# A change to a kernel

A Trainium2 kernel in raw Bass. Each change is traced through the code before it is run; then its result is given, and at the end why.

## The inputs

From the reference program:

~~~python
kernel_name = 'mk_seq_postln_d1_jaxref_r4_c9e7ab'
_drawn_inputs = setup_inputs
def setup_inputs(seed: int=0):
    np.random.seed(seed)
    _w = jnp.asarray
    def _L0_attn_setup():
        import jax, jax.numpy as jnp
        import numpy as np
        B, T, D_MODEL, D_STATE = (8, 512, 256, 64)
        key = jax.random.key(seed)
        ks = jax.random.split(key, 11)
        def lecun(k, shape):
            fan_in = shape[0]
            return jax.random.normal(k, shape, jnp.float32) / jnp.sqrt(jnp.float32(fan_in))
        return {'x': jax.random.normal(ks[0], (B, T, D_MODEL), jnp.float32), 'W_in': lecun(ks[1], (D_MODEL, D_STATE)), 'b_in': jnp.zeros((D_STATE,), jnp.float32), 'W_gate': lecun(ks[2], (D_MODEL, D_MODEL)), 'b_gate': jnp.zeros((D_MODEL,), jnp.float32), 'A': lecun(ks[3], (D_STATE, D_STATE)), 'Bm': lecun(ks[4], (D_STATE, D_STATE)), 'C': lecun(ks[5], (D_MODEL, D_STATE)), 'D': lecun(ks[6], (D_MODEL, D_STATE)), 'W_out': lecun(ks[7], (D_MODEL, D_MODEL)), 'b_out': jnp.zeros((D_MODEL,), jnp.float32)}
    _L0_attn_in = _L0_attn_setup()
    def _L0_ffn_setup():
        import jax, jax.numpy as jnp
        import numpy as np
        def _binarize(w):
            alpha = jax.lax.stop_gradient(jnp.mean(jnp.abs(w), axis=1, keepdims=True))
            bw = alpha * jnp.sign(w)
            return w + jax.lax.stop_gradient(bw - w)
        key = jax.random.key(seed)
        k1, k2, k3, k4, k5 = jax.random.split(key, 5)
        D, H = (256, 1024)
        x = jax.random.normal(k1, (64, 196, D), dtype=jnp.float32)
        w1 = jax.random.normal(k2, (H, D), dtype=jnp.float32) * 0.02
        b1 = jax.random.normal(k3, (H,), dtype=jnp.float32) * 0.02
        w2 = jax.random.normal(k4, (D, H), dtype=jnp.float32) * 0.02
        b2 = jax.random.normal(k5, (D,), dtype=jnp.float32) * 0.02
        return {'x': x, 'w1': w1, 'b1': b1, 'w2': w2, 'b2': b2}
    _L0_ffn_in = _L0_ffn_setup()
    _d = {'L0_attn_x': _L0_attn_in['x'], 'L0_attn_W_in': _L0_attn_in['W_in'], 'L0_attn_b_in': _L0_attn_in['b_in'], 'L0_attn_W_gate': _L0_attn_in['W_gate'], 'L0_attn_b_gate': _L0_attn_in['b_gate'], 'L0_attn_A': _L0_attn_in['A'], 'L0_attn_Bm': _L0_attn_in['Bm'], 'L0_attn_C': _L0_attn_in['C'], 'L0_attn_D': _L0_attn_in['D'], 'L0_attn_W_out': _L0_attn_in['W_out'], 'L0_attn_b_out': _L0_attn_in['b_out'], 'L0_ffn_w1': _L0_ffn_in['w1'], 'L0_ffn_b1': _L0_ffn_in['b1'], 'L0_ffn_w2': _L0_ffn_in['w2'], 'L0_ffn_b2': _L0_ffn_in['b2']}
    _x0 = _d['L0_attn_x']
    _d['L0_attn_x'] = jax.random.normal(jax.random.fold_in(jax.random.key(seed), 1), (2, 4096, 256), dtype=_x0.dtype)
    del _x0
    return _d
def setup_inputs(seed=0):
    import zlib
    import numpy as np
    out = dict(_drawn_inputs(seed))
    spreads = {'L0_attn_b_in': (0.0, 0.52), 'L0_attn_b_gate': (0.0, 0.727), 'L0_attn_b_out': (0.0, 0.1)}
    factors = {'L0_ffn_b1': 8.0, 'L0_ffn_b2': 2.923}
    for name, (base, spread) in spreads.items():
        noise = np.random.default_rng([zlib.crc32(name.encode()), seed]).standard_normal(out[name].shape)
        drawn = base * np.exp(spread * noise) if base else spread * noise
        out[name] = jnp.asarray(drawn.astype(out[name].dtype))
    for name, factor in factors.items():
        out[name] = (out[name] * factor).astype(out[name].dtype)
    return out
~~~

## The kernel

This version passes the check below. Parts that the changes do not touch are left out, as marked.

~~~python
from contextlib import ExitStack
import concourse.bass as bass
from concourse import mybir
F32 = mybir.dt.float32
F16 = mybir.dt.float16
F32R = mybir.dt.float32r
I32 = mybir.dt.int32
ALU = mybir.AluOpType
ACT = mybir.ActivationFunctionType
AX = mybir.AxisListType
P = 128
STEPS = 4
RING = 3
WARM = 40
LN_EPS = 1e-5
GUESS_TOLERANCE = 2.0 ** -18
X_SCALE = 1024.0
TOP = 2.0 ** 14
EXPONENT_BITS = 0x7F800000
def gated_rnn_ffn(nc, x, W_in, b_in, W_gate, b_gate, A, Bm, C, D, W_out, b_out, w1, b1, w2, b2, out):
    BATCH, T, DM = x.shape
    NS = A.shape[0]
    H = w1.shape[0]
    KD = DM // P
    HC = H // P
    CHUNKS = P // BATCH
    L = T // CHUNKS
    NB = L // STEPS
    N = STEPS * P
    T0 = L - WARM
    B0 = T0 // STEPS
    PREP = 10
    WHOLE_U = 3
    BEFORE = 5
    IN_PARTS = NB - 2
    GATE_ORDER = (9, 12, 15, 2, 5, 0, 1, 6, 7, 8, 3, 4, 10, 11, 13, 14)
    FIRST_Y = (WARM + 11 * STEPS + 2, WARM + 12 * STEPS + 2)
    FIRST_OUT = WARM + L - 7
    assert NS == 64 and KD == 2 and L % STEPS == 0 and T0 % STEPS == 0 and N == 512 and HC == 8
    assert B0 % 2 == 0 and NB % 2 == 0 and sorted(GATE_ORDER) == list(range(NB))
    assert all(GATE_ORDER[p] == (B0 + WHOLE_U + RING * p) % NB for p in range(BEFORE))
    def turned_at(t):
        return divmod(t + 2 * STEPS, STEPS)
    def pieces_at(t):
        if t < WHOLE_U * STEPS or t in FIRST_Y or FIRST_OUT <= t < FIRST_OUT + STEPS:
            return 0
        return 1 if turned_at(t)[0] < NB + 1 and t < NB * STEPS - 7 else 2 if t < NB * STEPS - STEPS else 3
    def pieces_before(t):
        return sum(pieces_at(i) for i in range(t))
    def gate_half_done(g):
        return next((t for t in range(WARM + L) if pieces_before(t + 1) >= 6 * g + 6), WARM + L)
    x_rows = x.rearrange("b (c s) d -> (b c) s d", s=L)
    out_rows = out.rearrange("b (c s) d -> (b c) s d", s=L)
    with ExitStack() as ctx:
        def sb(name, shape, dt=F32):
            return ctx.enter_context(nc.sbuf_tensor(name, shape, dt))
        def sem(name):
            return ctx.enter_context(nc.semaphore(name))
        xT = sb("xT", [P, NB, KD, N])
        with nc.sbuf_tensor("gT_parts", [P, NB, KD, N], F32R) as gT_parts:
            pass
        gT = sb("gT", [P, NB, KD, N])
        hu = sb("hu", [P, L + 1, P])
        with nc.sbuf_tensor("w_in", [P, KD, P], F32) as w_in:
            pass
        cd_lo = sb("cd_lo", [P, DM], F32R)
        w_gate = sb("w_gate", [P, KD, DM])
        w_out_hi = sb("w_out_hi", [P, KD, DM], F32R)
        w_out_lo = sb("w_out_lo", [P, KD, DM], F32R)
        w_rec = sb("w_rec", [P, P])
        with nc.sbuf_tensor("w_pack", [P, KD, P], F32R) as w_pack:
            pass
        cd_hi = sb("cd_hi", [P, DM], F32R)
        w1s = sb("w1s", [P, HC, KD, P], F16)
        w2s = sb("w2s", [P, KD, HC, P], F16)
        b_in_col = sb("b_in_col", [P, 1])
        b_gate_col = sb("b_gate_col", [P, KD])
        b1_col = sb("b1_col", [P, HC])
        alpha1 = sb("alpha1", [P, HC])
        alpha2 = sb("alpha2", [P, KD])
        alpha2_row = sb("alpha2_row", [P, DM])
        half_b_out = sb("half_b_out", [P, DM])
        b2_row = sb("b2_row", [P, DM])
        ident = sb("ident", [P, P])
        small = sb("small", [P, 32])
        neg_half = sb("neg_half", [P, STEPS])
        neg_one = sb("neg_one", [P, STEPS])
        eps = sb("eps", [P, STEPS])
        flag_i = sb("flag_i", [1, 1], I32)
        with nc.sbuf_tensor("xg_hi", [P, 2, KD, N], F32R) as xg_hi, nc.sbuf_tensor("xg_lo", [P, 2, KD, N], F32R) as xg_lo:
            pass
        x_load = sb("x_load", [P, STEPS, DM])
        hu_hi = sb("hu_hi", [P, STEPS, P], F32R)
        hu_lo = sb("hu_lo", [P, STEPS, P], F32R)
        ys_hi = sb("ys_hi", [P, KD, N], F32R)
        ys_lo = sb("ys_lo", [P, KD, N], F32R)
        x1_rows = sb("x1_rows", [P, STEPS, DM])
        with nc.sbuf_tensor("w_gate_hi", [P, KD, DM], F32R) as w_gate_hi, \
                nc.sbuf_tensor("w_gate_lo", [P, KD, DM], F32R) as w_gate_lo:
            pass
        hid = sb("hid", [P, 3, 2, N], F16)
        stats = sb("stats", [P, 2, STEPS, 6])
        moments = sb("moments", [P, 2, STEPS, 2])
        rstd1 = sb("rstd1", [P, STEPS])
        rstd2 = sb("rstd2", [P, NB, STEPS])
        shift2 = sb("shift2", [P, NB, STEPS])
        bank = [ctx.enter_context(nc.psum_tensor(f"bank{i}", [P, N], F32)) for i in range(8)]
        s_win = sem("w_in_in")
        s_bin = sem("b_in_in")
        s_wrec = sem("recurrence_weights_in")
        s_wb = sem("gate_weights_in")
        s_wc = sem("late_weights_in")
        s_w12 = sem("ffn_weights_in")
        s_x0 = [sem(f"first_step_in{i}") for i in range(STEPS)]
        s_xin = [sem(f"x_block_in{i}") for i in range(RING)]
        s_const = sem("constants_ready")
        s_ident = sem("identity_steps")
        s_zero = sem("zero_tile_ready")
        s_h0 = sem("initial_state_ready")
        s_xt = sem("x_transposed")
        s_xtr = sem("xT_ready")
        s_umm = sem("u_product")
        s_u = sem("u_ready")
        s_scan = sem("scan_product")
        s_h = sem("state_ready")
        s_wgs = sem("w_gate_parts_ready")
        s_xgh = [sem(f"gate_x_hi_ready{i}") for i in range(2)]
        s_xgl = [sem(f"gate_x_parts_ready{i}") for i in range(2)]
        s_gmm = sem("gate_product")
        s_g = sem("gate_ready")
        s_cmp = sem("compare_steps")
        s_cnt = sem("mismatches_counted")
        s_flag = sem("flag_ready")
        s_rscan = sem("repair_product")
        s_rh = sem("repair_state")
        s_done = sem("states_final")
        s_prep = sem("prep_chain")
        s_sgn = sem("signs_ready")
        s_cdp = sem("cd_transposed")
        s_cd = sem("cd_ready")
        s_xph = sem("x_high_part_ready")
        s_xpl = sem("x_low_part_ready")
        s_wp = sem("w_in_parts_ready")
        s_uc = sem("u_rest_copied")
        s_wt = sem("sign_weights_turned")
        s_mt = sem("bound_transposed")
        s_m1 = sem("bound_reduced")
        s_mb = sem("bound_broadcast")
        s_a2p = sem("alpha2_broadcast")
        s_dg = sem("alpha2_diagonal")
        s_scale = sem("scales_ready")
        s_hb = sem("half_bias_ready")
        s_again = sem("products_after_repair")
        s_redo = sem("first_block_after_repair")
        s_huhi = sem("hu_hi_ready")
        s_hulo = sem("hu_lo_ready")
        s_ymm = sem("y_product")
        s_yd = sem("y_less_x_ready")
        s_t = sem("gated_y_ready")
        s_ys = sem("ys_ready")
        s_yhi = sem("ys_hi_ready")
        s_ylo = sem("ys_lo_ready")
        s_wsplit = sem("w_out_parts_ready")
        s_omm = sem("out_product")
        s_xl = sem("x_reloaded")
        s_xb = sem("x_plus_bias_ready")
        s_sum1 = sem("first_sum_ready")
        s_sp1 = sem("first_spread_ready")
        s_v1 = sem("first_moments_ready")
        s_e1 = sem("first_variance_with_eps")
        s_rs1 = sem("first_rstd_ready")
        s_sp2 = sem("second_spread_ready")
        s_v2 = sem("second_moments_ready")
        s_e2 = sem("second_norm_steps")
        s_rs2 = sem("second_scale_and_shift_ready")
        s_x1 = sem("x1_ready")
        s_x1t = sem("x1_transposed")
        s_xhi = sem("x1_hi_ready")
        s_xlo = sem("x1_lo_ready")
        s_x1c = sem("x1_rows_copied")
        s_xtd = sem("x1_parts_turned")
        s_x1b = sem("residual_ready")
        s_f1 = sem("hidden_product")
        s_gelu = sem("gelu_ready")
        s_hhi = sem("hidden_hi_ready")
        s_hlo = sem("hidden_lo_ready")
        s_f2 = sem("ffn_product")
        s_f2_first = sem("last_ffn_product_first_pair")
        s_scaled = sem("ffn_scaled")
        s_r2 = sem("ffn_residual_ready")
        s_or = sem("out_ready")
        s_or_pool = sem("out_ready_by_gpsimd")
        s_or_last = sem("last_out_ready")
        s_last_sum = sem("last_sum_ready")
        s_last_root = sem("last_roots")
        s_last_shift = sem("last_shift_ready")
        s_st = sem("out_stored")
        y0_hu_hi, y0_hu_lo = (gT_parts[:, 10, i].rearrange("p (s r) -> p s r", r=P) for i in range(2))
        y0_stage = gT[:, 11]
        y0_hi = gT_parts[:, 13]
        y0_lo = gT_parts[:, 14]
        redo_stage = x1_rows[:, :, :].rearrange("p s d -> p (s d)").rearrange("p (k n) -> p k n", k=KD)
        ident16 = hid[:, 2, 1, 0:P]
        zeros = hid[:, 0, 0, :]
        def xrow_buf(slot):
            return gT[:, 6 + slot].rearrange("p k n -> p (k n)").rearrange("p (s d) -> p s d", d=DM)
        def parts_of(o):
            place, other = divmod(o - WHOLE_U, RING)
            if other:
                return xg_hi[:, 1], xg_lo[:, 1]
            return (gT_parts[:, 0], gT_parts[:, 1]) if place % 2 else (xg_hi[:, 0], xg_lo[:, 0])
        u_rest = hid[:, 2, 0, :].bitcast(F32)
        def pair_of(which):
            return bank[which][:, :].rearrange("p (e d) -> p e d", d=DM)
        def rows_of(buf, n):
            return buf[:, n].rearrange("p k n -> p (k n)").rearrange("p (s d) -> p s d", d=DM)
# ... lines 217 to 240 left out
        HALVES = (slice(0, NS), slice(NS, P))
        PAIRS = ((0, 1), (2, 3))
        HIDDEN_BANKS = (3, 4, 5)
        TURNED = 2
        def beside(n, half):
            return hu[HALVES[half], bass.ds(n * STEPS + (1 - half), STEPS), :]
        def y_bank(n, m):
            return bank[2 + m if n < 2 else 2]
        def out_bank(n, pair):
            return bank[(4 if n == 0 else 6) + pair]
        def due(b):
            return 0 <= b < NB
# ... lines 253 to 275 left out
            def load_x(b):
                sp.wait_ge(s_sum1, b * 2)
                sp.dma_start(x_load[:, :, :], x_rows[:, b * STEPS:(b + 1) * STEPS, :]).then_inc(s_xl, 16)
            def turn(b, pair):
                sp.wait_ge(s_xlo, b * 2 + pair + 1)
                sp.dma_start(x1T[:, b, pair].rearrange("p h s k r -> p (h s k) r"),
                             x1_parts[:, b, pair].rearrange("p h c -> p (h c)"), transpose=True).then_inc(s_xtd, 16)
            def store(b):
                sp.wait_ge(s_or, b + 1)
                sp.dma_start(out_rows[:, b * STEPS:(b + 1) * STEPS, :], rows_of(gT, b)).then_inc(s_st, 16)
# ... lines 286 to 303 left out
        def _(pool):
# ... lines 305 to 328 left out
            pool.tensor_tensor(w_pack[:, :, 0:NS], w_in[:, :, NS:P], w_pack[:, :, NS:P].bitcast(F32),
                               ALU.subtract).then_inc(s_wp, 1)
            pool.wait_ge(s_wb, 32)
            pool.wait_ge(s_umm, 1)
            pool.tensor_copy(w_gate_hi[:, :, :], w_gate[:, :, :]).then_inc(s_wgs, 1)
            pool.wait_ge(s_wgs, 1)
            pool.tensor_tensor(w_gate_lo[:, :, :], w_gate[:, :, :], w_gate_hi[:, :, :].bitcast(F32),
                               ALU.subtract).then_inc(s_wgs, 1)
            for o in range(WHOLE_U, NB):
                high, low = parts_of(o)
                j = (B0 + o) % NB
                for half in range(2):
                    at = slice(half * (N // 2), (half + 1) * (N // 2))
                    pool.wait_ge(s_xph, (o - WHOLE_U) * 2 + half + 1)
                    pool.tensor_tensor(low[:, :, at], xT[:, j, :, at], high[:, :, at].bitcast(F32),
                                       ALU.subtract).then_inc(s_xpl, 1)
            def hu_low(b, half):
                pool.wait_ge(s_huhi, b * 2 + half + 1)
                high, low = (hu_hi, hu_lo) if b > 0 else (y0_hu_hi, y0_hu_lo)
                pool.tensor_tensor(low[HALVES[half], :, :], beside(b, half), high[HALVES[half], :, :].bitcast(F32),
                                   ALU.subtract).then_inc(s_hulo, 1)
                pool.wait_ge(s_hulo, b * 2 + half + 1)
            def mix(b, m):
                pool.wait_ge(s_t, b * KD + m + 1)
                pool.tensor_tensor(gT[:, b, m, :], gT[:, b, m, :], xT[:, b, m, :], ALU.add).then_inc(s_ys, 1)
            def ys_low(b, m):
                pool.wait_ge(s_yhi, b * KD + m + 1)
                whole, high, low = (gT[:, b], ys_hi, ys_lo) if b > 0 else (y0_stage, y0_hi, y0_lo)
                pool.tensor_tensor(low[:, m, :], whole[:, m, :], high[:, m, :].bitcast(F32),
                                   ALU.subtract).then_inc(s_ylo, 1)
            def add_bias(b):
                pool.wait_ge(s_xl, b * 16 + 16)
                pool.tensor_tensor(x_load[:, :, :], x_load[:, :, :],
                                   half_b_out[:, None, :].broadcast_to([P, STEPS, DM]), ALU.add).then_inc(s_xb, 1)
            def residual(b):
                if b < TURNED:
                    pool.wait_ge(s_x1, b * 2 + 2)
                else:
                    pool.wait_ge(s_x1c, (b - TURNED + 1) * 2)
                    pool.wait_ge(s_xtd, (b - TURNED + 1) * 32)
                pool.tensor_tensor(rows_of(gT, b), x1_rows[:, :, :],
                                   b2_row[:, None, :].broadcast_to([P, STEPS, DM]), ALU.add).then_inc(s_x1b, 1)
            def first_rstd(b, pair):
                tiles = slice(2 * pair, 2 * pair + 2)
                pool.wait_ge(s_v1, b * 2 + pair + 1)
                pool.tensor_tensor(rstd1[:, tiles], moments[:, 0, tiles, 1], eps[:, tiles], ALU.add).then_inc(s_e1, 1)
                pool.wait_ge(s_e1, b * 2 + pair + 1)
                pool.tensor_tensor(rstd1[:, tiles], rstd1[:, tiles], neg_half[:, tiles], ALU.pow).then_inc(s_rs1, 1)
            def second_rstd(b, tiles, moments_done, steps_done):
                pool.wait_ge(s_v2, moments_done)
                pool.tensor_tensor(rstd2[:, b, tiles], moments[:, 1, tiles, 1], eps[:, tiles], ALU.add)
                pool.tensor_tensor(shift2[:, b, tiles], moments[:, 1, tiles, 0], neg_one[:, tiles],
                                   ALU.mult).then_inc(s_e2, 1)
                pool.wait_ge(s_e2, steps_done + 1)
                pool.tensor_tensor(rstd2[:, b, tiles], rstd2[:, b, tiles], neg_half[:, tiles], ALU.pow).then_inc(s_e2, 1)
                pool.wait_ge(s_e2, steps_done + 2)
                pool.tensor_tensor(shift2[:, b, tiles], shift2[:, b, tiles], rstd2[:, b, tiles],
                                   ALU.mult).then_inc(s_rs2, 1)
            ALL_TILES = slice(0, STEPS)
# ... lines 388 to 409 left out
            def gate_x_low(place):
                pool.wait_ge(s_xgh[0], (place - BEFORE - 1) // 2 + 1)
                for k in range(KD):
                    pool.tensor_tensor(xg_lo[:, 0, k, :], xT[:, GATE_ORDER[place], k, :], xg_hi[:, 0, k, :].bitcast(F32),
                                       ALU.subtract).then_inc(s_xgl[0], 1)
            for place in (6, 8, 10):
                gate_x_low(place)
# ... lines 417 to 472 left out
        def _(act):
# ... lines 474 to 495 left out
            def u_copy(o, half):
                act.wait_ge(s_umm, o * 2 + half + 1)
                act.wait_ge(s_u, o * 2 + half)
                nc.scalar.activation(u_rest[NS:P, :], bank[4 + half][0:NS, 0:N // 2], ACT.Copy).then_inc(s_uc, 1)
            def sign_quarter(which, quarter):
                stage, sign = ((w1_stage, w1_sgn), (w2_stage, w2_sgn))[which]
                at = slice(quarter * 2, quarter * 2 + 2) if which == 0 else slice(None)
                cols = slice(None) if which == 0 else slice(quarter * (H // 4), (quarter + 1) * (H // 4))
                if quarter == 0:
                    act.wait_ge(s_w12, 32)
                done = nc.scalar.activation(sign[:, at, cols], stage[:, at, cols], ACT.Sign)
                if quarter == 3:
                    done.then_inc(s_sgn, 1)
            SIGN_STEPS = (28, 32, 34, 38, 40, 44, 46, 50)
# ... lines 510 to 540 left out
            def ys_high(b, m):
                act.wait_ge(s_ys, b * KD + m + 1)
                if m == 0 and b > 0:
                    act.wait_ge(s_omm, b * 2)
                nc.scalar.activation(ys_hi[:, m, :], gT[:, b, m, :], ACT.Copy).then_inc(s_yhi, 1)
            def x1_hi(b, pair):
                if b < TURNED:
                    act.wait_ge(s_x1t, b * 2 + pair + 1)
                    high = x1T[:, b, pair, 0].rearrange("p s k r -> p (s k r)")
                else:
                    act.wait_ge(s_x1, b * 2 + pair + 1)
                    high = x1_parts[:, b, pair, 0]
                nc.scalar.activation(high, bank[6 + pair][:, :], ACT.Copy, scale=X_SCALE).then_inc(s_xhi, 1)
            def x1_copy(b, pair):
                act.wait_ge(s_xlo, b * 2 + pair + 1)
                act.wait_ge(s_x1b, b)
                nc.scalar.activation(x1_rows[:, 2 * pair:2 * pair + 2, :], pair_of(6 + pair), ACT.Copy).then_inc(s_x1c, 1)
            def hu_high(b, half):
                if half == 0 and b > 1:
                    act.wait_ge(s_ymm, b * KD)
                elif half == 0:
                    act.wait_ge(s_gmm, IN_PARTS * KD)
                nc.scalar.activation(hu_hi[HALVES[half], :, :], beside(b, half), ACT.Copy).then_inc(s_huhi, 1)
            def hidden_gelu(b, c):
                which = HIDDEN_BANKS[c % 3]
                act.wait_ge(s_f1, b * HC + c + 1)
                nc.scalar.activation(bank[which][:, :], bank[which][:, :], ACT.Gelu, bias=b1_col[:, c:c + 1],
                                     scale=alpha1[:, c:c + 1]).then_inc(s_gelu, 1)
            def hidden_hi(b, c):
                act.wait_ge(s_gelu, b * HC + c + 1)
                if b > 0 or c >= 3:
                    act.wait_ge(s_f2, b * HC + c - 2 if c >= 3 else b * HC + (-1, 0, -2)[c])
                nc.scalar.activation(hid[:, c % 3, 0, :], bank[HIDDEN_BANKS[c % 3]][:, :], ACT.Copy,
                                     scale=hid_scale[:, 0:1]).then_inc(s_hhi, 1)
            def second_norm(b, t):
                act.wait_ge(s_rs2, b + 1)
                done = nc.scalar.activation(rows_of(gT, b)[:, t, :], rows_of(gT, b)[:, t, :], ACT.Identity,
                                            bias=shift2[:, b, t:t + 1], scale=rstd2[:, b, t:t + 1])
                if t == STEPS - 1:
                    done.then_inc(s_or, 1)
# ... lines 581 to 687 left out
        def _(pe):
            def transpose_step(o, s):
                if s % 2 == 0 and o > 0:
                    pe.wait_ge(s_xtr, (o - 1) * 2 + s // 2 + 1)
                if s == 0 and o > 0:
                    pe.wait_ge(s_xin[o % RING], 16 * (o // RING + (1 if o % RING else 0)))
                for k in range(KD):
                    at = (s % 2 * KD + k) * P
                    done = nc.tensor.transpose(bank[s // 2][:, at:at + P], xrow_buf(o % RING)[:, s, k * P:(k + 1) * P],
                                               ident[:, :])
                done.then_inc(s_xt, 1)
            def u_whole(o, half):
                j = (B0 + o) % NB
                pe.wait_ge(s_xtr, o * 2 + half + 1)
                for k in range(KD):
                    done = nc.tensor.matmul(bank[4 + half][:, 0:N // 2], w_in[:, k, :],
                                            xT[:, j, k, half * (N // 2):(half + 1) * (N // 2)],
                                            start=(k == 0), stop=(k == KD - 1))
                done.then_inc(s_umm, 1)
            def u_part(o, half, part):
                pe.wait_ge((s_xph, s_xpl)[part], (o - WHOLE_U) * 2 + half + 1)
                for k in range(KD):
                    done = nc.tensor.matmul(bank[4 + half][:, 0:N // 2], w_pack[:, k, :],
                                            parts_of(o)[part][:, k, half * (N // 2):(half + 1) * (N // 2)],
                                            start=(part == 0 and k == 0), stop=(part == 1 and k == KD - 1))
                if part == 1:
                    done.then_inc(s_umm, 1)
            def scan_step(t, parity, done_sem):
                nc.tensor.matmul(bank[6 + parity][:, 0:P], w_rec[:, :], hu[:, t, :],
                                 start=True, stop=True).then_inc(done_sem, 1)
            def keep_warm(products, cols):
                for i in range(products):
                    nc.tensor.matmul(bank[7][:, 0:cols], zeros[:, 0:P], zeros[:, 0:cols], start=True, stop=True)
# ... lines 721 to 733 left out
            def gate_product(place, m, k):
                if k == 0:
                    pe.wait_ge(s_g, place * KD - KD + m + 1)
                done = nc.tensor.matmul(bank[m][:, :], w_gate[:, k, m * P:(m + 1) * P], xT[:, GATE_ORDER[place], k, :],
                                        start=(k == 0), stop=(k == KD - 1))
                if k == KD - 1:
                    done.then_inc(s_gmm, 1)
# ... lines 741 to 760 left out
            def y_of(n, m, done_sem):
                cols = slice(m * P, (m + 1) * P)
                high, low = (hu_hi, hu_lo) if n > 0 or done_sem is s_again else (y0_hu_hi, y0_hu_lo)
                parts = ((cd_hi, high), (cd_lo, high), (cd_hi, low))
                for i, (w, rows) in enumerate(parts):
                    done = nc.tensor.matmul(y_bank(n, m)[:, :], w[:, cols], rows[:, :, :].rearrange("p s r -> p (s r)"),
                                            start=(i == 0), stop=(i == len(parts) - 1))
                done.then_inc(done_sem, 1)
            def y_products(n, m):
                if n == 0:
                    pe.wait_ge(s_prep, 10)
                pe.wait_ge(s_hulo, n * 2 + 2)
                if n > 1 or (n == 1 and m == 0):
                    pe.wait_ge(s_t, n * KD + m)
                y_of(n, m, s_ymm)
            def out_of(n, tile, done_sem=None):
                pair, e = divmod(tile, 2)
                rows = slice(tile * P, (tile + 1) * P)
                high, low = (ys_hi, ys_lo) if n > 0 or done_sem is s_again else (y0_hi, y0_lo)
                parts = [(ys, w, k) for k in range(KD)
                         for ys, w in ((high[:, k, rows], w_out_hi), (high[:, k, rows], w_out_lo),
                                       (low[:, k, rows], w_out_hi))]
                for i, (ys, w, k) in enumerate(parts):
                    done = nc.tensor.matmul(out_bank(n, pair)[:, e * DM:(e + 1) * DM], ys, w[:, k, :],
                                            start=(i == 0), stop=(i == len(parts) - 1))
                if e == 1:
                    done.then_inc(s_omm if done_sem is None else done_sem, 1)
            def out_products(n, pair):
                pe.wait_ge(s_ylo, n * KD + KD)
                if n <= TURNED:
                    pe.wait_ge(s_xlo, n * 2 - 1 + pair)
                else:
                    pe.wait_ge(s_x1c, (n - TURNED) * 2 - 1 + pair)
                for tile in PAIRS[pair]:
                    out_of(n, tile)
# ... lines 796 to 864 left out
            def gate_half(place, m):
                for k in range(KD):
                    gate_product(place, m, k)
# ... lines 868 to 875 left out
            with pe.If(differ):
                with pe.Fori(0, CHUNKS) as r:
                    with pe.Fori(0, L // 2) as j:
                        for s in range(2):
                            pe.wait_ge(s_rh, r * (L + 1) + j * 2 + s + 1)
                            scan_step(j * 2 + s, s, s_rscan)
                pe.wait_ge(s_redo, 2)
                for m in range(KD):
                    y_of(0, m, s_again)
                pe.wait_ge(s_redo, 2 + 5 * KD)
                for tile in range(STEPS):
                    out_of(0, tile, s_again)
            def x1_transposes(n, pair):
                pe.wait_ge(s_x1, n * 2 + pair + 1)
                for e in range(2):
                    for k in range(KD):
                        at = (e * KD + k) * P
                        done = nc.tensor.transpose(bank[6 + pair][:, at:at + P],
                                                   x1_rows[:, 2 * pair + e, k * P:(k + 1) * P], ident[:, :])
                done.then_inc(s_x1t, 1)
# ... lines 896 to 967 left out
            out_products(1, 1)
            hidden(0, 2)
            ffn_out(0, 0)
            hidden(0, 3)
            ffn_out(0, 1)
            hidden(0, 4)
            x1_transposes(1, 0)
            y_products(3, 0)
            hidden(0, 5)
            ffn_out(0, 2)
            ffn_out(0, 3)
            hidden(0, 6)
            x1_transposes(1, 1)
            out_products(2, 0)
            hidden(0, 7)
            ffn_out(0, 4)
            for n in range(1, NB - 1):
                iteration(n)
            hidden(NB - 1, 0)
            ffn_out(NB - 2, 5)
            hidden(NB - 1, 1)
            ffn_out(NB - 2, 6)
            ffn_out(NB - 2, 7)
            hidden(NB - 1, 2)
            hidden(NB - 1, 3)
            hidden(NB - 1, 4)
            ffn_out(NB - 1, 0)
            ffn_out(NB - 1, 1)
            hidden(NB - 1, 5)
            ffn_out(NB - 1, 2)
            hidden(NB - 1, 6)
            ffn_out(NB - 1, 3)
            hidden(NB - 1, 7)
            for c in range(4, HC):
                ffn_out(NB - 1, c)
        @block.vector
        def _(dve):
            def x_out(o, half):
                j = (B0 + o) % NB
                dve.wait_ge(s_xt, o * STEPS + half * 2 + 2)
                at = half * (N // 2)
                nc.vector.tensor_copy(xT[:, j, :, at:at + N // 2].rearrange("p k (s r) -> p s k r", r=P),
                                      bank[half][:, :].rearrange("p (s k r) -> p s k r", s=2, k=KD)).then_inc(s_xtr, 1)
            def x_high(o, half):
                j = (B0 + o) % NB
                place, other = divmod(o - WHOLE_U, RING)
                dve.wait_ge(s_xtr, o * 2 + half + 1)
                if other == 0 and place > 1 and half == 0:
                    dve.wait_ge(s_gmm, (place - 1) * KD)
                at = slice(half * (N // 2), (half + 1) * (N // 2))
                nc.vector.tensor_copy(parts_of(o)[0][:, :, at], xT[:, j, :, at]).then_inc(s_xph, 1)
            def u_out(o, half):
                j = (B0 + o) % NB
                steps = hu[NS:P, j * STEPS + half * 2:j * STEPS + half * 2 + 2, :].rearrange("p s r -> p (s r)")
                product = bank[4 + half][NS:P, 0:N // 2]
                if o < WHOLE_U:
                    dve.wait_ge(s_umm, o * 2 + half + 1)
                    nc.vector.tensor_scalar(steps, product, b_in_col[NS:P, :], None, ALU.add).then_inc(s_u, 1)
                else:
                    dve.wait_ge(s_uc, (o - WHOLE_U) * 2 + half + 1)
                    nc.vector.scalar_tensor_tensor(out=steps, in0=product, scalar=b_in_col[NS:P, :], in1=u_rest[NS:P, :],
                                                   op0=ALU.add, op1=ALU.add).then_inc(s_u, 1)
            def gate_x_hi(place):
                slot = place % 2
                if place > BEFORE:
                    dve.wait_ge(s_gmm, (place - 1) * KD)
                nc.vector.tensor_copy(xg_hi[:, slot, :, :], xT[:, GATE_ORDER[place], :, :]).then_inc(s_xgh[slot], 1)
            def gate_x_lo(place):
                dve.wait_ge(s_xgh[1], (place - BEFORE) // 2 + 1)
                nc.vector.tensor_tensor(xg_lo[:, 1, :, :], xT[:, GATE_ORDER[place], :, :], xg_hi[:, 1, :, :].bitcast(F32),
                                        ALU.subtract).then_inc(s_xgl[1], KD)
            x_out(0, 0)
            dve.wait_ge(s_bin, 16)
            u_out(0, 0)
            x_out(0, 1)
            u_out(0, 1)
            x_out(1, 0)
            x_out(1, 1)
            u_out(1, 0)
            x_out(2, 0)
            u_out(1, 1)
            x_out(2, 1)
            x_out(3, 0)
            u_out(2, 0)
            x_high(3, 0)
            x_out(3, 1)
            u_out(2, 1)
            x_high(3, 1)
            for o in range(2, NB - 1):
                if o >= WHOLE_U:
                    u_out(o, 1)
                    x_out(o + 1, 1)
                    x_high(o + 1, 1)
                if o + 2 < NB:
                    x_out(o + 2, 0)
                u_out(o + 1, 0)
                if o + 2 < NB:
                    x_high(o + 2, 0)
            gate_x_hi(5)
            u_out(NB - 1, 1)
            gate_x_lo(5)
            dve.wait_ge(s_w12, 32)
            nc.vector.tensor_reduce(alpha1[:, :], w1_stage, AX.X, ALU.add, apply_absolute_value=True)
            gate_x_hi(6)
            nc.vector.tensor_reduce(alpha2[:, :], w2_stage, AX.X, ALU.add, apply_absolute_value=True).then_inc(s_prep, 1)
            gate_x_hi(7)
            gate_x_lo(7)
            dve.wait_ge(s_prep, 1)
            dve.wait_ge(s_wc, 96)
            nc.vector.tensor_copy(w_out_hi[:, :, :], w_out_stage).then_inc(s_wsplit, 1)
            dve.wait_ge(s_wsplit, 1)
            nc.vector.tensor_tensor(w_out_lo[:, :, :], w_out_stage, w_out_hi[:, :, :].bitcast(F32),
                                    ALU.subtract).then_inc(s_wsplit, 1)
            dve.wait_ge(s_wsplit, 2)
            nc.vector.memset(ones, 1.0)
            gate_x_hi(8)
            dve.wait_ge(s_const, 3)
            for k in range(KD):
                nc.vector.tensor_scalar(diag[:, k, :], ident[:, :], alpha2[:, k:k + 1], 1.0 / H, ALU.mult,
                                        ALU.mult).then_inc(s_dg, 1)
            nc.vector.scalar_tensor_tensor(out=abs_b1, in0=b1_col[:, :], scalar=-1.0, in1=b1_col[:, :], op0=ALU.mult,
                                           op1=ALU.max).then_inc(s_prep, 1)
            dve.wait_ge(s_prep, 2)
            nc.vector.tensor_tensor(bound, alpha1[:, :], abs_b1, ALU.add).then_inc(s_prep, 1)
            dve.wait_ge(s_prep, 3)
            nc.vector.tensor_reduce(bound_max, bound, AX.X, ALU.max).then_inc(s_prep, 1)
            nc.vector.tensor_scalar(alpha1[:, :], alpha1[:, :], 1.0 / (DM * X_SCALE), None, ALU.mult).then_inc(s_prep, 1)
            gate_x_hi(9)
            gate_x_lo(9)
            gate_x_hi(10)
            nc.vector.tensor_scalar(half_b_out[:, :], half_b_out[:, :], 0.5, None, ALU.mult).then_inc(s_hb, 1)
            dve.wait_ge(s_cdp, 1)
            nc.vector.tensor_copy(cd_hi[:, :], bank[2][:, 0:DM]).then_inc(s_cd, 1)
            dve.wait_ge(s_cd, 1)
            nc.vector.tensor_tensor(cd_lo[:, :], bank[2][:, 0:DM], cd_hi[:, :].bitcast(F32), ALU.subtract).then_inc(s_cd, 1)
            dve.wait_ge(s_mt, 1)
            nc.vector.tensor_reduce(bound_all, bank[4][0:1, 0:P], AX.X, ALU.max).then_inc(s_m1, 1)
            def first_y_high(half):
                dve.wait_ge(s_h, 1 + WARM + STEPS)
                dve.wait_ge(s_sgn, 2)
                nc.vector.tensor_copy(y0_hu_hi[HALVES[half], :, :], beside(0, half)).then_inc(s_huhi, 1)
            gate_x_hi(11)
            first_y_high(0)
            first_y_high(1)
            gate_x_lo(11)
            dve.wait_ge(s_mb, 1)
            nc.vector.tensor_scalar(bound_pow, bank[5][:, 0:1], 2.0 ** -100, None, ALU.max).then_inc(s_prep, 1)
            dve.wait_ge(s_prep, 6)
            nc.vector.tensor_single_scalar(bound_pow.bitcast(I32), bound_pow.bitcast(I32), EXPONENT_BITS,
                                           ALU.bitwise_and).then_inc(s_prep, 1)
            dve.wait_ge(s_prep, 7)
            nc.vector.tensor_scalar(inv_scale, bound_pow, 1.0 / TOP, None, ALU.mult).then_inc(s_prep, 1)
            dve.wait_ge(s_prep, 8)
            nc.vector.reciprocal(hid_scale, inv_scale).then_inc(s_prep, 1)
            dve.wait_ge(s_a2p, 1)
            nc.vector.tensor_scalar(alpha2_row[:, :], bank[3][:, 0:DM], inv_scale, None, ALU.mult).then_inc(s_prep, 1)
            gate_x_hi(12)
            def less_x(n, m):
                dve.wait_ge(s_ymm, n * KD + m + 1)
                nc.vector.tensor_tensor(y_bank(n, m)[:, :], y_bank(n, m)[:, :], xT[:, n, m, :],
                                        ALU.subtract).then_inc(s_yd, 1)
            def gate_y(n, m):
                dve.wait_ge(s_yd, n * KD + m + 1)
                nc.vector.tensor_tensor(gT[:, n, m, :], y_bank(n, m)[:, :], gT[:, n, m, :], ALU.mult).then_inc(s_t, 1)
            def first_gate(m):
                dve.wait_ge(s_yd, m + 1)
                nc.vector.tensor_tensor(y_bank(0, m)[:, :], y_bank(0, m)[:, :], gT[:, 0, m, :], ALU.mult).then_inc(s_t, 1)
            def first_mix(m):
                dve.wait_ge(s_t, m + 1)
                nc.vector.tensor_tensor(y0_stage[:, m, :], y_bank(0, m)[:, :], xT[:, 0, m, :], ALU.add).then_inc(s_ys, 1)
            def first_high(m):
                dve.wait_ge(s_ys, m + 1)
                nc.vector.tensor_copy(y0_hi[:, m, :], y0_stage[:, m, :]).then_inc(s_yhi, 1)
            less_x(0, 0)
            gate_x_hi(13)
            first_gate(0)
            gate_x_lo(13)
            first_mix(0)
            less_x(0, 1)
            first_gate(1)
            first_high(0)
            first_mix(1)
            first_high(1)
            dve.wait_ge(s_h, 1 + WARM + L)
            nc.vector.tensor_tensor(gap, end_state, guess, ALU.subtract).then_inc(s_cmp, 1)
            dve.wait_ge(s_cmp, 1)
            nc.vector.tensor_reduce(gap_max, gap, AX.XY, ALU.max, apply_absolute_value=True).then_inc(s_cmp, 1)
            dve.wait_ge(s_cmp, 2)
            nc.vector.tensor_scalar(gap_flag, gap_max, GUESS_TOLERANCE, None, ALU.is_gt).then_inc(s_cmp, 1)
            dve.wait_ge(s_cnt, 1)
            nc.vector.tensor_copy(flag_i[:, :], bank[2][0:1, 0:1]).then_inc(s_flag, 1)
            dve.wait_ge(s_flag, 1)
            differ = dve.value_load(flag_i[0:1, 0:1], min_val=0, max_val=NS)
            with dve.If(differ):
                dve.wait_ge(s_omm, 2)
                nc.vector.tensor_copy(guess, end_state).then_inc(s_rh, 1)
                with dve.Fori(1, CHUNKS) as r:
                    dve.wait_ge(s_rh, r * (L + 1))
                    nc.vector.tensor_copy(guess, end_state).then_inc(s_rh, 1)
                dve.wait_ge(s_rh, CHUNKS * (L + 1))
                nc.vector.tensor_copy(hu_hi[HALVES[0], :, :], beside(0, 0)).then_inc(s_redo, 1)
                dve.wait_ge(s_redo, 1)
                nc.vector.tensor_tensor(hu_lo[HALVES[0], :, :], beside(0, 0),
                                        hu_hi[HALVES[0], :, :].bitcast(F32), ALU.subtract).then_inc(s_redo, 1)
                for m in range(KD):
                    y = y_bank(0, m)[:, :]
                    dve.wait_ge(s_again, m + 1)
                    nc.vector.tensor_tensor(y, y, xT[:, 0, m, :], ALU.subtract).then_inc(s_redo, 1)
                    dve.wait_ge(s_redo, 3 + 5 * m)
                    nc.vector.tensor_tensor(y, y, gT[:, 0, m, :], ALU.mult).then_inc(s_redo, 1)
                    dve.wait_ge(s_redo, 4 + 5 * m)
                    nc.vector.tensor_tensor(redo_stage[:, m, :], y, xT[:, 0, m, :], ALU.add).then_inc(s_redo, 1)
                    dve.wait_ge(s_redo, 5 + 5 * m)
                    nc.vector.tensor_copy(ys_hi[:, m, :], redo_stage[:, m, :]).then_inc(s_redo, 1)
                    dve.wait_ge(s_redo, 6 + 5 * m)
                    nc.vector.tensor_tensor(ys_lo[:, m, :], redo_stage[:, m, :], ys_hi[:, m, :].bitcast(F32),
                                            ALU.subtract).then_inc(s_redo, 1)
                dve.wait_ge(s_again, KD + 2)
            nc.vector.tensor_copy(small[:, 31:32], inv_scale).then_inc(s_done, 1)
            nc.vector.tensor_copy(small[:, 30:31], inv_scale).then_inc(s_scale, 1)
            def out_pair(n, pair):
                return out_bank(n, pair)[:, :].rearrange("p (e d) -> p e d", d=DM)
            def first_sum(n, pair):
                dve.wait_ge(s_omm, n * 2 + pair + 1)
                dve.wait_ge(s_xb, n + 1)
                nc.vector.scalar_tensor_tensor(out=out_pair(n, pair), in0=x_load[:, 2 * pair:2 * pair + 2, :], scalar=2.0,
                                               in1=out_pair(n, pair), op0=ALU.mult, op1=ALU.add).then_inc(s_sum1, 1)
            def first_spread(n, pair):
                dve.wait_ge(s_sum1, n * 2 + pair + 1)
                for e in range(2):
                    done = nc.vector.bn_stats(stats[:, 0, 2 * pair + e, :], out_bank(n, pair)[:, e * DM:(e + 1) * DM])
                done.then_inc(s_sp1, 1)
            def first_moments(n, pair):
                dve.wait_ge(s_sp1, n * 2 + pair + 1)
                for t in PAIRS[pair]:
                    done = nc.vector.bn_aggr(moments[:, 0, t, :], stats[:, 0, t, :])
                done.then_inc(s_v1, 1)
            def first_norm(n, pair):
                dve.wait_ge(s_rs1, n * 2 + pair + 1)
                if n < TURNED and n > 0:
                    dve.wait_ge(s_x1b, n)
                for e in range(2):
                    t = 2 * pair + e
                    row = out_bank(n, pair)[:, e * DM:(e + 1) * DM]
                    done = nc.vector.tensor_scalar(x1_rows[:, t, :] if n < TURNED else row, row,
                                                   moments[:, 0, t, 0:1], rstd1[:, t:t + 1], ALU.subtract, ALU.mult)
                done.then_inc(s_x1, 1)
            def x1_lo(n, pair):
                dve.wait_ge(s_xhi, n * 2 + pair + 1)
                if n < TURNED:
                    high, low = (x1T[:, n, pair, h].rearrange("p s k r -> p (s k r)") for h in range(2))
                else:
                    high, low = (x1_parts[:, n, pair, h] for h in range(2))
                nc.vector.scalar_tensor_tensor(out=low, in0=bank[6 + pair][:, :], scalar=X_SCALE, in1=high,
                                               op0=ALU.mult, op1=ALU.subtract).then_inc(s_xlo, 1)
            def hidden_lo(n, c):
                dve.wait_ge(s_hhi, n * HC + c + 1)
                nc.vector.scalar_tensor_tensor(out=hid[:, c % 3, 1, :], in0=bank[HIDDEN_BANKS[c % 3]][:, :],
                                               scalar=hid_scale[:, 0:1], in1=hid[:, c % 3, 0, :], op0=ALU.mult,
                                               op1=ALU.subtract).then_inc(s_hlo, 1)
            def ffn_scale(n, pair):
                dve.wait_ge(s_f2, n * HC + HC)
                nc.vector.tensor_tensor(pair_of(pair), pair_of(pair),
                                        alpha2_row[:, None, :].broadcast_to([P, 2, DM]), ALU.mult).then_inc(s_scaled, 1)
            def second_sum(n, pair):
                rows = rows_of(gT, n)[:, 2 * pair:2 * pair + 2, :]
                dve.wait_ge(s_x1b, n + 1)
                dve.wait_ge(s_scaled, n * 2 + pair + 1)
                nc.vector.tensor_tensor(rows, pair_of(pair), rows, ALU.add).then_inc(s_r2, 1)
            def second_spread(n, pair):
                dve.wait_ge(s_r2, n * 2 + pair + 1)
                if pair == 0 and n > 0:
                    dve.wait_ge(s_v2, n)
                for t in PAIRS[pair]:
                    done = nc.vector.bn_stats(stats[:, 1, t, :], rows_of(gT, n)[:, t, :])
                done.then_inc(s_sp2, 1)
            def second_moments(n):
                dve.wait_ge(s_sp2, n * 2 + 2)
                if n > 0:
                    dve.wait_ge(s_rs2, n)
                for t in range(STEPS):
                    done = nc.vector.bn_aggr(moments[:, 1, t, :], stats[:, 1, t, :])
                done.then_inc(s_v2, 1)
            def iteration(n):
                if due(n - 2):
                    second_moments(n - 2)
                if due(n + 1):
                    first_sum(n + 1, 0)
                    first_spread(n + 1, 0)
                if due(n - 1):
                    hidden_lo(n - 1, 6)
                if due(n + 1):
                    first_moments(n + 1, 0)
                if due(n + 2):
                    less_x(n + 2, 1)
                if due(n - 1):
                    hidden_lo(n - 1, 7)
                if due(n + 1):
                    first_sum(n + 1, 1)
                    first_norm(n + 1, 0)
                    first_spread(n + 1, 1)
                if due(n + 2):
                    gate_y(n + 2, 1)
                if due(n + 1):
                    first_moments(n + 1, 1)
                if due(n):
                    hidden_lo(n, 0)
                if due(n - 1):
                    ffn_scale(n - 1, 0)
                    ffn_scale(n - 1, 1)
                    second_sum(n - 1, 0)
                    second_sum(n - 1, 1)
                if due(n):
                    hidden_lo(n, 1)
                if due(n + 1):
                    first_norm(n + 1, 1)
                    x1_lo(n + 1, 0)
                if due(n):
                    hidden_lo(n, 2)
                if due(n + 1):
                    x1_lo(n + 1, 1)
                if due(n):
                    hidden_lo(n, 3)
                if due(n - 1):
                    second_spread(n - 1, 0)
                if due(n + 3):
                    less_x(n + 3, 0)
                if due(n - 1):
                    second_spread(n - 1, 1)
                if due(n):
                    hidden_lo(n, 4)
                if due(n + 3):
                    gate_y(n + 3, 0)
                if due(n):
                    hidden_lo(n, 5)
            first_sum(0, 0)
            first_spread(0, 0)
            first_moments(0, 0)
            first_sum(0, 1)
            first_spread(0, 1)
            first_moments(0, 1)
            less_x(1, 0)
            gate_y(1, 0)
            first_norm(0, 0)
            first_norm(0, 1)
            less_x(1, 1)
            gate_y(1, 1)
            x1_lo(0, 0)
            x1_lo(0, 1)
            less_x(2, 0)
            gate_y(2, 0)
            first_sum(1, 0)
            first_spread(1, 0)
            first_moments(1, 0)
            less_x(2, 1)
            hidden_lo(0, 0)
            gate_y(2, 1)
            first_sum(1, 1)
            hidden_lo(0, 1)
            first_spread(1, 1)
            first_norm(1, 0)
            hidden_lo(0, 2)
            first_moments(1, 1)
            hidden_lo(0, 3)
            less_x(3, 0)
            first_norm(1, 1)
            hidden_lo(0, 4)
            x1_lo(1, 0)
            gate_y(3, 0)
            hidden_lo(0, 5)
            x1_lo(1, 1)
            for n in range(1, NB - 1):
                iteration(n)
            hidden_lo(NB - 2, 6)
            second_moments(NB - 3)
            hidden_lo(NB - 2, 7)
            hidden_lo(NB - 1, 0)
            hidden_lo(NB - 1, 1)
            for pair in range(2):
                ffn_scale(NB - 2, pair)
            for pair in range(2):
                second_sum(NB - 2, pair)
            hidden_lo(NB - 1, 2)
            second_spread(NB - 2, 0)
            hidden_lo(NB - 1, 3)
            second_spread(NB - 2, 1)
            hidden_lo(NB - 1, 4)
            second_moments(NB - 2)
            for c in range(5, HC):
                hidden_lo(NB - 1, c)
            def last_scale(pair):
                dve.wait_ge(s_f2_first if pair == 0 else s_f2, 1 if pair == 0 else NB * HC)
                if pair == 1:
                    dve.wait_ge(s_x1b, NB)
                nc.vector.tensor_tensor(pair_of(0) if pair == 0 else x1_rows[:, 2:4, :], pair_of(pair),
                                        alpha2_row[:, None, :].broadcast_to([P, 2, DM]), ALU.mult).then_inc(s_scaled, 1)
            def last_moments(pair):
                if pair == 0:
                    dve.wait_ge(s_rs2, NB - 1)
                dve.wait_ge(s_sp2, NB * 2 - 1 + pair)
                for t in PAIRS[pair]:
                    done = nc.vector.bn_aggr(moments[:, 1, t, :], stats[:, 1, t, :])
                done.then_inc(s_v2, 1)
            last_scale(0)
# ... lines 1372 to 1384 left out
            for t in PAIRS[1]:
                row = rows_of(gT, NB - 1)[:, t, :]
                done = nc.vector.tensor_scalar(row, row, moments[:, 1, t, 0:1], rstd2[:, NB - 1, t:t + 1],
                                               ALU.subtract, ALU.mult)
            done.then_inc(s_or_last, 1)
_INS = ['L0_attn_x', 'L0_attn_W_in', 'L0_attn_b_in', 'L0_attn_W_gate', 'L0_attn_b_gate', 'L0_attn_A', 'L0_attn_Bm',
        'L0_attn_C', 'L0_attn_D', 'L0_attn_W_out', 'L0_attn_b_out', 'L0_ffn_w1', 'L0_ffn_b1', 'L0_ffn_w2', 'L0_ffn_b2']
def kernel(**inputs):
# ... lines 1393 to 1398 left out
    for name in _INS:
        a = _np.ascontiguousarray(inputs[name])
        arrays[f"in_{name}"] = a
        args.append(nc.dram_tensor(f"in_{name}", a.shape, _mybir.dt.from_np(a.dtype), kind="ExternalInput").ap())
    shape = arrays["in_L0_attn_x"].shape
    args.append(nc.dram_tensor("out_rows", shape, _mybir.dt.float32, kind="ExternalOutput").ap())
# ... lines 1405 to 1408 left out
~~~

## The check

Each version is built for the chip and then run in the instruction-level simulator with its race detector on. The run must end, and the outputs must be finite and agree with the reference within bounds. A version can fail by a data race, a semaphore race, a deadlock, NaN or inf, wrong values, a read of memory that it has not written, or a refusal by the build. The simulator fills memory that was never written with NaN and refuses most reads of bytes that still belong to an earlier tile.

## Change 1, to the kernel above

~~~diff
--- before.py
+++ after.py
@@ -13,7 +13,7 @@
 RING = 3
 WARM = 40
 LN_EPS = 1e-5
-GUESS_TOLERANCE = 2.0 ** -18
+GUESS_TOLERANCE = 2.0 ** -60
 X_SCALE = 1024.0
 TOP = 2.0 ** 14
 EXPONENT_BITS = 0x7F800000
@@ -1165,10 +1165,14 @@
                     dve.wait_ge(s_rh, r * (L + 1))
                     nc.vector.tensor_copy(guess, end_state).then_inc(s_rh, 1)
                 dve.wait_ge(s_rh, CHUNKS * (L + 1))
-                nc.vector.tensor_copy(hu_hi[HALVES[0], :, :], beside(0, 0)).then_inc(s_redo, 1)
+                for half in range(2):
+                    done = nc.vector.tensor_copy(hu_hi[HALVES[half], :, :], beside(0, half))
+                done.then_inc(s_redo, 1)
                 dve.wait_ge(s_redo, 1)
-                nc.vector.tensor_tensor(hu_lo[HALVES[0], :, :], beside(0, 0),
-                                        hu_hi[HALVES[0], :, :].bitcast(F32), ALU.subtract).then_inc(s_redo, 1)
+                for half in range(2):
+                    done = nc.vector.tensor_tensor(hu_lo[HALVES[half], :, :], beside(0, half),
+                                                   hu_hi[HALVES[half], :, :].bitcast(F32), ALU.subtract)
+                done.then_inc(s_redo, 1)
                 for m in range(KD):
                     y = y_bank(0, m)[:, :]
                     dve.wait_ge(s_again, m + 1)
~~~

### Trace

1. Hunks in order.
 - `GUESS_TOLERANCE` goes from 2^-18 to 2^-60. It feeds only `gap_flag`, and through it `flag_i` and `differ`.
 - The single copy into `hu_hi[HALVES[0]]` becomes two copies, partitions 0–63 and 64–127. One `s_redo` increment sits on the second.
 - The single subtract into `hu_lo[HALVES[0]]` becomes two in the same way, with one `s_redo` increment.

2. Effect of the constant. `gap_max` is a per-row maximum of |end_state − guess|, compared with `ALU.is_gt`. An fp32 gap of one ulp near 1 is about 2^-23, which lies below 2^-18 but above 2^-60. So `differ` is probably nonzero now, and the `If(differ)` bodies run. The count stays at most NS = 64, inside `max_val=NS`. 2^-60 is a normal fp32 immediate, so it is legal.

3. Shapes: CHUNKS = 128/2 = 64, L = 64, NB = 16, T0 = 24, B0 = 6. Does the repair chain end? DVE first copies `guess`, giving `s_rh` = 1. PE at r=0, t=0 waits for 1, and at t=63 for 64. If the unseen ACT part adds one per step, `s_rh` reaches 65. DVE at r=1 waits `r * (L + 1)` = 65 and adds one, and PE waits 66. At r=63 DVE waits 4095, and PE's last wait is 4095+63+1 = 4159. The final DVE wait is 4160. The counts fit; ACT's branch lies in left-out lines.

4. `s_redo` counts. The copy pair gives 1 and the subtract pair gives 2. For m=0 the five operations reach 7, with waits 3, 4, 5, 6. For m=1 they reach 12, with waits 8, 9, 10, 11. PE waits 2, then `2 + 5 * KD` = 12. Putting the increment only on the second instruction of each pair preserves every number. `s_again` gets 2 from `y_of` and 2 from odd tiles, meeting `KD + 2` = 4.

5. Does one increment cover both copies? The Trainium skill on the Vector engine warns that a same-engine read after write is unsafe without a semaphore or an intervening operation. The half-0 copy is followed by the half-1 copy, and `dve.wait_ge(s_redo, 1)` waits for the later one. VectorE's queue is strict FIFO and the writes are disjoint. The subtract pair closes likewise at PE's `pe.wait_ge(s_redo, 2)`.

6. Are the new operands legal? `beside(0, 1)` is `hu[64:128, 0:4, :]`, and `hu_hi[64:128]` and `hu_lo[64:128]` start at the same partition. Both SBUF inputs of the subtract start in quadrant 2, so the Vector page's hang condition does not arise. All shapes are [64, 4, 128].

7. Are these the right bytes? `first_y_high(1)` uses the same `beside(0, half)`: u at steps 0–3 beside h at steps 1–4. `y_of(0, m, s_again)` multiplies all 128 rows of `hu_hi` and `hu_lo`. In the printed earlier branch only rows 0–63 were refreshed; the first pass had put block 0 into `y0_hu_hi`. The change fills the missing rows.

8. Could the new half overwrite live data? If allocation is stack-like, the released `xg_hi`/`xg_lo` pair takes 16 KiB, and `x_load` (4 KiB), `hu_hi` (2), `hu_lo` (2), `ys_hi` and `ys_lo` (4 each) cover it. `hu_hi` and `hu_lo` would then lie on `xg_hi` slot 1, read by PE for place 13. PE's gate order is partly left out. The new rows follow the same `s_rh` 4160 wait as the old rows, downstream of every scan product in PE's branch, and matmuls complete in order.

9. Is block 1 already in `hu_hi`? `hu_high(1, 0)` waits `s_gmm` ≥ 28, which alone does not order it after the repair. DVE increments `s_done` and `s_scale` only after `s_again` ≥ 4. Whether ACT waits on either lies in left-out lines; this remains the open risk.

10. Other bytes in the branch: `dve.wait_ge(s_omm, 2)` lets the first block's products finish before `guess` changes. `gT[:, 0]` still holds the gate because `first_gate` writes `y_bank`. `redo_stage` is `x1_rows`, next written by `first_norm` later on this queue. Banks 2–5 are rewritten with `start`, and `first_sum(0, 0)` follows the `s_again` wait.

11. Forecast: the repair path now probably runs, with matching counters and complete operands, so a pass is likely. The riskiest new access is the upper-half write of `hu_hi`, closed toward PE by `pe.wait_ge(s_redo, 2)`. If it fails, a race with ACT's next `hu_high`, or wrong values, would be first.

Verdict before the run: it passes the check (chance of passing: 75 in 100).

### Result

The version passed the check.

## Why change 1 passed

A near version read memory that it had not written, or went out of bounds:

~~~text
RuntimeError: Attempt to read data for sbuf tensor hu_hi (id: 37) accessed memory that's potentially conflicting with
  - xg_hi (line 90, 
~~~

From that version to this one:

~~~diff
--- before.py
+++ after.py
@@ -1166,8 +1166,12 @@
                     nc.vector.tensor_copy(guess, end_state).then_inc(s_rh, 1)
                 dve.wait_ge(s_rh, CHUNKS * (L + 1))
-                nc.vector.tensor_copy(hu_hi[HALVES[0], :, :], beside(0, 0)).then_inc(s_redo, 1)
+                for half in range(2):
+                    done = nc.vector.tensor_copy(hu_hi[HALVES[half], :, :], beside(0, half))
+                done.then_inc(s_redo, 1)
                 dve.wait_ge(s_redo, 1)
-                nc.vector.tensor_tensor(hu_lo[HALVES[0], :, :], beside(0, 0),
-                                        hu_hi[HALVES[0], :, :].bitcast(F32), ALU.subtract).then_inc(s_redo, 1)
+                for half in range(2):
+                    done = nc.vector.tensor_tensor(hu_lo[HALVES[half], :, :], beside(0, half),
+                                                   hu_hi[HALVES[half], :, :].bitcast(F32), ALU.subtract)
+                done.then_inc(s_redo, 1)
                 for m in range(KD):
                     y = y_bank(0, m)[:, :]
~~~

The riskiest read is in PE's `If(differ)`: `y_of(0, m, s_again)` takes `hu_hi` and `hu_lo` because `done_sem is s_again`, and `rows[:, :, :]` reads all 128 partitions. The first pass of block 0 went to `y0_hu_hi` and `y0_hu_lo`, so nothing printed has filled `hu_hi` before this branch. In the passing version the loops over `HALVES` write partitions 0–63 and 64–127 of both tensors. Each pair ends in one `s_redo` increment, and `pe.wait_ge(s_redo, 2)` precedes the products.

The near version wrote only `HALVES[0]`. Its message, a read of `hu_hi` that conflicts with `xg_hi`, fits rows 64–127 still holding gate operands in reused space. The reader is likely that `y_of` matmul; the message does not name the instruction. The deciding rule, from the check, is that the simulator refuses most reads of bytes that still belong to an earlier tile. The run also shows the branch is entered in the near version.

The kernel before the change has the same half-only lines. What protected it is likely that `differ` was zero at 2^-18, so the branch was skipped; no printed run shows the flag. On a chip the stale rows would likely give wrong values in block 0 whenever the repair ran (not run).

The trace in hindsight. Step 7 decided it: all 128 rows are multiplied, the old branch refreshed 64, and block 0 had gone to `y0_hu_hi`. It did not say outright that reading the other 64 would be refused as stale. Recounting gives the same 4159, 4160, 12 and 28, and the 4 KiB offset that puts `hu_hi` on slot 1 of `xg_hi`. 

The near run settles the "probably" of step 2 for that version and the overlap that step 8 set under an "if". The pass settles, for the simulator, the doubt of step 9 about ACT's `hu_high(1, 0)`, though the line that orders it is left out. Step 3's ACT share and step 8's gate order also rested on left-out lines.

To carry over. When a change makes a rarely taken repair branch run, check that every partition its matmuls read from a reused buffer is written, under that buffer's name, before the wait that releases PE.
